# A change to a kernel

A Trainium2 kernel in raw Bass. Each change is traced through the code before it is run; then its result is given, and at the end why.

## The inputs

From the reference program:

~~~python
kernel_name = 'mk_gnn_ffn_d2_gnn_r32_bdd3d2'
~~~

The reference program's inputs, by name, type and shape:

~~~text
x: float32 [256, 512]
src: int32 [8192]
dst: int32 [8192]
L0_gnn_weight: float32 [512, 512]
L0_gnn_bias: float32 [512]
L0_ffn_g_w: float32 [64, 512]
L0_ffn_gate_bias: float32 [64]
L0_ffn_w1: float32 [66, 512, 64]
L0_ffn_w2: float32 [66, 64, 512]
L0_ffn_w3: float32 [66, 512, 64]
L1_gnn_W_l: float32 [512, 512]
L1_gnn_W_r: float32 [512, 512]
L1_gnn_b: float32 [512]
L1_ffn_ln_scale: float32 [512]
L1_ffn_ln_bias: float32 [512]
L1_ffn_shared_in_w: float32 [2048, 512]
L1_ffn_shared_out_w: float32 [512, 1024]
L1_ffn_shared_out_b: float32 [512]
L1_ffn_expert_in_w: float32 [2048, 512]
L1_ffn_expert_out_weight: float32 [8, 512, 1024]
L1_ffn_expert_out_bias: float32 [8, 512]
L1_ffn_group_gate_w: float32 [2, 512]
L1_ffn_expert_gate_w: float32 [8, 512]
L1_ffn_group_bias: float32 [2]
L1_ffn_expert_bias: float32 [8]
~~~

## The kernel

This version passes the check below. Parts that the changes do not touch are left out, as marked.

~~~python
from contextlib import ExitStack
import concourse.bass as bass
from concourse import mybir
F32 = mybir.dt.float32
F32R = mybir.dt.float32r
BF16 = mybir.dt.bfloat16
I32 = mybir.dt.int32
U32 = mybir.dt.uint32
ALU = mybir.AluOpType
ACT = mybir.ActivationFunctionType
AX = mybir.AxisListType
P = 128
TOKENS, FEATURES, EDGES = 256, 512, 8192
TILES = TOKENS // P
CHUNKS = FEATURES // P
EDGE_COLS = EDGES // P
LN_EPS = 1e-5
EXPERTS, TOP_K, PAIRS, ROUTED_PAIRS = 64, 6, 33, 32
UNITS, HIDDEN_CHUNKS, EXPERTS1, GROUPS = 16, 8, 8, 2
GATES1 = EXPERTS1 + GROUPS
SLOTS = 4
SLAB_W = 2048
PAIR_W = 1536
UNIT_W = 1024
GCN_SLAB = 0
PAIR_SLAB = 1
SAGE_R_SLAB = PAIR_SLAB + PAIRS
SAGE_L_SLAB = SAGE_R_SLAB + 1
IN_SLAB = SAGE_L_SLAB + 1
IN_SLABS = UNITS // 2
OUT_SLAB = IN_SLAB + IN_SLABS
OUT_SLABS = 2 + 2 * EXPERTS1
SLABS = OUT_SLAB + OUT_SLABS
HOT_COLS, HOT_BUFS = 4, 4
HOT_GROUPS = EDGE_COLS // HOT_COLS
ACT_GROUPS = 2
DVE_GROUPS = HOT_GROUPS - ACT_GROUPS
LOOP_FIRST, LOOP_ROUNDS = 3, 6
LOOP_END = LOOP_FIRST + LOOP_ROUNDS * SLOTS
BIG = 1e30
def slab_width(s):
    return PAIR_W if PAIR_SLAB <= s < SAGE_R_SLAB else SLAB_W
def used_value(s):
    return s + 1 if s < IN_SLAB else s + 1 - IN_SLABS
def build(nc, x_in, src_in, dst_in, gcn_w_in, gcn_b_in, pairs_in, gates_in, gate_bias_in,
          sage_r_in, sage_l_in, sage_b_in, ln_scale_in, ln_bias_in, units_in, outs_in, out_bias_in,
          gate1_bias_in, out):
    with ExitStack() as ctx:
        def sb(name, shape, dt=F32):
            return ctx.enter_context(nc.sbuf_tensor(name, shape, dt))
        def sem(name):
            return ctx.enter_context(nc.semaphore(name))
# ... lines 53 to 55 left out
        gates = sb("gates", [P, CHUNKS, P])
        gates_hi = sb("gates_hi", [P, CHUNKS, P], F32R)
# ... lines 58 to 65 left out
        iota_i = sb("iota_i", [P, TOKENS], I32)
        iota_b = sb("iota_b", [P, TOKENS, HOT_COLS], BF16)
# ... lines 68 to 72 left out
        ident_r = sb("ident_r", [P, P], F32R)
        edges_i = sb("edges_i", [P, 2, EDGE_COLS], I32)
        edges_b = sb("edges_b", [P, 2, EDGE_COLS], BF16)
        edges_f = sb("edges_f", [P, 2, ACT_GROUPS * HOT_COLS])
        hot_slots = range(2, SLOTS)
        hot = [raw[slot][:].bitcast(BF16).rearrange("p (b e n j) -> p b e n j", e=2, n=TOKENS, j=HOT_COLS)[:, b]
               for slot in hot_slots for b in range(HOT_BUFS // len(hot_slots))]
        count_t = sb("count_t", [P, TILES, TOKENS])
        both_ways = sb("both_ways", [P, TILES, TOKENS])
# ... lines 82 to 88 left out
        resid = sb("resid", [P, TILES, FEATURES])
        hot_act = [sb("hot_act", [P, 2, TOKENS, HOT_COLS], BF16),
                   resid[:].rearrange("p t f -> p (t f)").bitcast(BF16).rearrange("p (e n j) -> p e n j", e=2, j=HOT_COLS)]
        z = sb("z", [P, TILES, FEATURES])
        zT_hi = sb("zT_hi", [P, CHUNKS, TOKENS], F32R)
# ... lines 94 to 135 left out
        bank = [ctx.enter_context(nc.psum_tensor(f"bank{i}", [P, 512], F32)) for i in range(8)]
        y = bank[0:2]
        gate_ps = bank[2:4]
        up_ps = bank[4:6]
        misc = bank[6:8]
        pair_banks = [(gate_ps[0], up_ps[0]), (gate_ps[1], up_ps[1]), (y[0], y[1]), (misc[0], misc[1])]
        edges_in, x_in_s, consts_in = sem("edges_in"), sem("x_in"), sem("consts_in")
        raw_in = [sem(f"raw_in{i}") for i in range(SLOTS)]
        hi_done, gcn_lo_done, lo_done = sem("hi_done"), sem("gcn_lo_done"), sem("lo_done")
        slab_used = sem("slab_used")
        gates_hi_done, gates_lo_done = sem("gates_hi_done"), sem("gates_lo_done")
        pool_const, pool_chain, pad_done = sem("pool_const"), sem("pool_chain"), sem("pad_done")
        selectors_done = sem("selectors_done")
        x1_hi_done, x1_lo_done, x2_copied = sem("x1_hi_done"), sem("x1_lo_done"), sem("x2_copied")
        bias_added = sem("bias_added")
        var_ready, rstd_ready, z_ready = sem("var_ready"), sem("rstd_ready"), sem("z_ready")
        transposed, zT_hi_done, zT_lo_done = sem("transposed"), sem("zT_hi_done"), sem("zT_lo_done")
        affine_in, scaled = sem("affine_in"), sem("scaled")
        hot_ready, hot_used = sem("hot_ready"), sem("hot_used")
        edges_f_ready, distance_done, act_hot_ready = sem("edges_f_ready"), sem("distance_done"), sem("act_hot_ready")
        count_copied, count_flipped = sem("count_copied"), sem("count_flipped")
        deg_ready, dinv_ready = sem("deg_ready"), sem("dinv_ready")
        u_hi_done, u_lo_done = sem("u_hi_done"), sem("u_lo_done")
        u_ps_ready, gcn_ready = sem("u_ps_ready"), sem("gcn_ready")
        logitsT_ready, logitsT_copied = sem("logitsT_ready"), sem("logitsT_copied")
        logits_ready, max_ready, exp_ready = sem("logits_ready"), sem("max_ready"), sem("exp_ready")
        comb_ready, comb_hi_done, comb_lo_done = sem("comb_ready"), sem("comb_hi_done"), sem("comb_lo_done")
        combT_ps, combT_ready, rows_in = sem("combT_ps"), sem("combT_ready"), sem("rows_in")
        up_ready, silu_done, glu_done = sem("up_ready"), sem("silu_done"), sem("glu_done")
        spread, g_done, g_hi_done, g_lo_done = sem("spread"), sem("g_done"), sem("g_hi_done"), sem("g_lo_done")
        agg_ready = sem("agg_ready")
        sage_ready = sem("sage_ready")
        logits1_ready = sem("logits1_ready")
        exp1_in, exp1_done = sem("exp1_in"), sem("exp1_done")
        count1_ready, count1T_ps, count1T_ready = sem("count1_ready"), sem("count1T_ps"), sem("count1T_ready")
        shared_ready, expert_ready, added = sem("shared_ready"), sem("expert_ready"), sem("added")
        dve_chain = sem("dve_chain")
        result_ready, stored = sem("result_ready"), sem("stored")
        block = ctx.enter_context(nc.Block())
        def g_parts(p):
            return 2 if p == PAIRS - 1 else p % 2
        def tile_of(a, t):
            return a[:, :, t * P:(t + 1) * P]
        def low_wait(eng, s):
            eng.wait_ge(lo_done, s)
        @block.sync
        def _(sp):
            def load(slot, source, width):
                sp.dma_start(raw[slot][:, 0:width], source).then_inc(raw_in[slot], 16)
            sp.dma_start(edges_i[:, 0, :], src_in.rearrange("(p j) -> p j", p=P)).then_inc(edges_in, 16)
            sp.dma_start(edges_i[:, 1, :], dst_in.rearrange("(p j) -> p j", p=P)).then_inc(edges_in, 16)
            sp.dma_start(x[:], x_in.rearrange("(t p) f -> p t f", p=P)).then_inc(x_in_s, 16)
            load(0, gcn_w_in, SLAB_W)
            for s in range(PAIR_SLAB, 2 * SLOTS):
                if s == hot_slots[0]:
                    sp.wait_ge(hot_used, HOT_GROUPS)
                elif s == SLOTS:
                    sp.wait_ge(gcn_lo_done, 1)
                elif s > SLOTS:
                    low_wait(sp, s - SLOTS)
                load(s % SLOTS, pairs_in[s - PAIR_SLAB], PAIR_W)
            with sp.Fori(0, 6) as i:
                for j in range(SLOTS):
                    s = 2 * SLOTS + SLOTS * i + j
                    low_wait(sp, s - SLOTS)
                    load(j, pairs_in[bass.ds(s - PAIR_SLAB, 1), :, :].rearrange("a p w -> p (a w)"), PAIR_W)
            sp.wait_ge(deg_ready, TILES)
            sp.dma_start(ln_scale, ln_scale_in.partition_broadcast(P)).then_inc(affine_in, 16)
            sp.dma_start(ln_bias, ln_bias_in.partition_broadcast(P)).then_inc(affine_in, 16)
            for s in range(8 * SLOTS, 12 * SLOTS):
                low_wait(sp, s - SLOTS)
                if s < SAGE_R_SLAB:
                    load(s % SLOTS, pairs_in[s - PAIR_SLAB], PAIR_W)
                elif s == SAGE_R_SLAB:
                    load(s % SLOTS, sage_r_in, SLAB_W)
                elif s == SAGE_L_SLAB:
                    load(s % SLOTS, sage_l_in, SLAB_W)
                elif s < OUT_SLAB:
                    load(s % SLOTS, units_in[s - IN_SLAB], SLAB_W)
                else:
                    load(s % SLOTS, outs_in[s - OUT_SLAB], SLAB_W)
            with sp.Fori(0, 3) as i:
                for j in range(SLOTS):
                    s = 12 * SLOTS + SLOTS * i + j
                    low_wait(sp, s - SLOTS)
                    load(j, outs_in[bass.ds(s - OUT_SLAB, 1), :, :].rearrange("a p w -> p (a w)"), SLAB_W)
            for s in range(15 * SLOTS, SLABS):
                low_wait(sp, s - SLOTS)
                load(s % SLOTS, outs_in[s - OUT_SLAB], SLAB_W)
            for t in range(TILES):
                sp.wait_ge(result_ready, t + 1)
                sp.dma_start(out[t * P:(t + 1) * P, :], resid[:, t, :]).then_inc(stored, 16)
            sp.wait_ge(stored, 16 * TILES)
        @block.gpsimd
        def _(pool):
            chain = [0]
            def link(ins):
                chain[0] += 1
                ins.then_inc(pool_chain, 1)
                pool.wait_ge(pool_chain, chain[0])
            link(nc.gpsimd.iota(iota_i[:], [[1, TOKENS]], base=0, channel_multiplier=0))
            nc.gpsimd.tensor_copy(iota_b[:], iota_i[:].unsqueeze(2).to_broadcast([P, TOKENS, HOT_COLS])).then_inc(pool_const, 1)
            link(nc.gpsimd.memset(ident[:], 0.0))
            nc.gpsimd.affine_select(out=ident[:], in_=ident[:], compare_op=ALU.not_equal, fill=1.0, base=0,
                                    pattern=[[-1, P]], channel_multiplier=1).then_inc(pool_const, 1)
            link(nc.gpsimd.memset(minus_half[:], -0.5))
            nc.gpsimd.memset(gates[:], 0.0).then_inc(pad_done, 1)
            def inverse_roots(n):
                for t in range(TILES):
                    pool.wait_ge(var_ready, TILES * (n - 1) + t + 1)
                    nc.gpsimd.tensor_tensor(rstd[:, t:t + 1], var_eps[:, t:t + 1], minus_half[:, t:t + 1],
                                            ALU.pow).then_inc(rstd_ready, 1)
            inverse_roots(1)
            pool.wait_ge(hi_done, GCN_SLAB + 1)
            nc.gpsimd.tensor_tensor(w_lo[0][:], raw[0][:], w_hi[0][:].bitcast(F32), ALU.subtract).then_inc(gcn_lo_done, 1)
            nc.gpsimd.tensor_copy(iota_f[:], iota_i[:, 0:EXPERTS]).then_inc(pool_const, 1)
            link(nc.gpsimd.memset(diag[:], 0.0))
            nc.gpsimd.affine_select(out=diag[:], in_=diag[:], compare_op=ALU.not_equal, fill=1.0, base=0,
                                    pattern=[[P, TILES], [-1, TOKENS]], channel_multiplier=1).then_inc(pool_const, 1)
            link(nc.gpsimd.memset(pair_sel_f[:], 1.0))
            link(nc.gpsimd.affine_select(out=pair_sel_f[:, 0:64], in_=pair_sel_f[:, 0:64], compare_op=ALU.is_ge,
                                         fill=0.0, base=1, pattern=[[0, 64]], channel_multiplier=-1))
            link(nc.gpsimd.affine_select(out=pair_sel_f[:, 64:P], in_=pair_sel_f[:, 64:P], compare_op=ALU.is_ge,
                                         fill=0.0, base=-2, pattern=[[0, 64]], channel_multiplier=1))
            nc.gpsimd.tensor_copy(pair_sel[:], pair_sel_f[:]).then_inc(selectors_done, 1)
            nc.gpsimd.tensor_copy(ident_r[:], ident[:]).then_inc(selectors_done, 1)
            nc.gpsimd.memset(count1[:], 1.0).then_inc(pool_const, 1)
            pool.wait_ge(gates_hi_done, 1)
            nc.gpsimd.tensor_tensor(gates_lo[:], gates[:], gates_hi[:].bitcast(F32), ALU.subtract).then_inc(gates_lo_done, 1)
            pool.wait_ge(x_in_s, 16)
            pool.wait_ge(consts_in, 16 * 6)
            pool.wait_ge(hot_used, HOT_GROUPS)
            for t in range(TILES):
                nc.gpsimd.tensor_tensor(resid[:, t, :], x[:, t, :], gcn_b[:], ALU.add).then_inc(bias_added, 1)
            pool.wait_ge(deg_ready, TILES)
            nc.gpsimd.tensor_tensor(dinv[:], deg[:], minus_half[:], ALU.pow).then_inc(dinv_ready, 1)
            inverse_roots(2)
            inverse_roots(3)
            for t in range(TILES):
                pool.wait_ge(x2_copied, t + 1)
                nc.gpsimd.tensor_tensor(x[:, t, :], resid[:, t, :], sage_b[:], ALU.add).then_inc(bias_added, 1)
            inverse_roots(4)
        @block.scalar
        def _(act):
            act.dma_start(gcn_b[:], gcn_b_in.partition_broadcast(P)).then_inc(consts_in, 16)
            act.wait_ge(pad_done, 1)
            act.dma_start(gates[:, :, 0:EXPERTS + GATES1], gates_in).then_inc(consts_in, 16)
            nc.scalar.activation(table_load[:], minus_half[:], ACT.Copy)
            act.dma_start(gate_bias[:], gate_bias_in.partition_broadcast(P)).then_inc(consts_in, 16)
            act.dma_start(sage_b[:], sage_b_in.partition_broadcast(P)).then_inc(consts_in, 16)
            act.dma_start(gate1_bias[:], gate1_bias_in.partition_broadcast(P)).then_inc(consts_in, 16)
            act.dma_start(out_bias[:], out_bias_in).then_inc(consts_in, 16)
            def high(s, slot, width, used=None):
                act.wait_ge(raw_in[slot], (s - slot) * (16 // SLOTS) + 16)
                if used is not None:
                    act.wait_ge(slab_used, used)
                nc.scalar.activation(w_hi[slot][:, 0:width], raw[slot][:, 0:width], ACT.Copy).then_inc(hi_done, 1)
            def split_tile(n, t):
                act.wait_ge(transposed, TILES * n + t + 1)
                nc.scalar.activation(tile_of(zT_hi, t), misc[t][:].rearrange("p (c n) -> p c n", c=CHUNKS),
                                     ACT.Copy).then_inc(zT_hi_done, 1)
            def split_transposed(n):
                for t in range(TILES):
                    split_tile(n, t)
            def copy_logits(n):
                act.wait_ge(logitsT_ready, n)
                nc.scalar.activation(logitsT[:], misc[0][:, 0:TOKENS], ACT.Copy).then_inc(logitsT_copied, 1)
            high(0, 0, SLAB_W)
            split_transposed(0)
            act.wait_ge(consts_in, 16 * 6)
            nc.scalar.activation(gates_hi[:], gates[:], ACT.Copy).then_inc(gates_hi_done, 1)
            high(PAIR_SLAB, PAIR_SLAB, PAIR_W)
            act.wait_ge(pool_const, 1)
            act.wait_ge(edges_f_ready, 1)
            for n in range(ACT_GROUPS):
                for e in range(2):
                    for j in range(HOT_COLS):
                        col = n * HOT_COLS + j
                        last = nc.scalar.activation(hot_act[n][:, e, :, j], iota_b[:, :, 0], ACT.Abs,
                                                    bias=edges_f[:, e, col:col + 1], scale=-1.0)
                last.then_inc(distance_done, 1)
                act.wait_ge(distance_done, n + 1)
                nc.scalar.activation(hot_act[n][:], hot_act[n][:], ACT.Relu, bias=1.0, scale=-1.0).then_inc(act_hot_ready, 1)
            for t in range(TILES):
                act.wait_ge(hot_used, HOT_GROUPS)
                nc.scalar.activation(count_t[:, t, :], gate_ps[t][:, 0:TOKENS], ACT.Copy).then_inc(count_copied, 1)
            for t, ready in enumerate((u_ps_ready, slab_used)):
                act.wait_ge(ready, 1)
                act.wait_ge(dinv_ready, 1)
                nc.scalar.activation(u_hi[:, t, :], y[t][:], ACT.Copy, scale=dinv[:, t:t + 1]).then_inc(u_hi_done, 1)
            for s in range(PAIR_SLAB + 1, SLOTS):
                high(s, s, PAIR_W)
            split_transposed(1)
            copy_logits(1)
            def act_silu(k, q, source=None):
                act.wait_ge(up_ready, k + 1)
                nc.scalar.activation(silu[q][:], (source or gate_ps[q])[:, 0:TOKENS], ACT.Silu).then_inc(silu_done, 1)
            def act_g_high(k, q, dest=None):
                act.wait_ge(g_done, k + 1)
                nc.scalar.activation(g_hi[q][:] if dest is None else dest, g[q][:], ACT.Copy).then_inc(g_hi_done, 1)
            for t in range(TILES):
                act.wait_ge(max_ready, 1)
# ... lines 338 to 340 left out
            act.wait_ge(comb_ready, TILES)
            nc.scalar.activation(comb_parts[:, :, :, 0, :], comb_by_place, ACT.Copy).then_inc(comb_hi_done, 1)
            act_g_high(0, 0)
            act.wait_ge(combT_ps, 1)
            nc.scalar.activation(combT[:], misc[0][:, 0:TOKENS], ACT.Copy).then_inc(combT_ready, 1)
            act.wait_ge(combT_ready, 1)
            act.dma_start(comb_rows.bitcast(F32).rearrange("r (a n) -> r a n", n=TOKENS),
                          combT[:].bitcast(F32)).then_inc(rows_in, 16)
            act_silu(1, 1)
            high(4, 0, PAIR_W, used=1)
            act_g_high(1, 1)
            high(5, 1, PAIR_W, used=2)
            act_silu(2, 0)
            act_g_high(2, 0)
            high(6, 2, PAIR_W, used=3)
            with act.Fori(0, LOOP_ROUNDS) as i:
                for j in range(SLOTS):
                    p = SLOTS * i + (LOOP_FIRST + j)
                    act_silu(p, (LOOP_FIRST + j) % 2)
                    act_g_high(p, (LOOP_FIRST + j) % 2)
                    high(p + 4, (LOOP_FIRST + j) % SLOTS, PAIR_W, used=p + 1)
            for p in range(LOOP_END, PAIRS):
                act_silu(p, p % 2)
                act_g_high(p, p % 2, g_hi[g_parts(p)][:])
                if p < PAIRS - 2:
                    high(p + 4, (p + 4) % SLOTS, slab_width(p + 4), used=p + 1)
                if p < LOOP_END + TILES:
                    t = p - LOOP_END
                    nc.scalar.activation(x1_hi[:, t, :], resid[:, t, :], ACT.Copy).then_inc(x1_hi_done, 1)
            for s in (SAGE_L_SLAB, IN_SLAB):
                high(s, s % SLOTS, SLAB_W, used=used_value(s - SLOTS))
            for t in range(TILES):
                act.wait_ge(z_ready, 2 * TILES + t + 1)
                nc.scalar.activation(resid[:, t, :], y[t][:], ACT.Copy).then_inc(x2_copied, 1)
                split_tile(2, t)
            for b in range(2):
                act.wait_ge(agg_ready, b + 1)
                nc.scalar.activation(aggT_hi[:, 2 * b:2 * b + 2, :],
                                     gate_ps[b][:].rearrange("p (c n) -> p c n", c=2), ACT.Copy).then_inc(zT_hi_done, 1)
            high(IN_SLAB + 1, (IN_SLAB + 1) % SLOTS, SLAB_W, used=used_value(IN_SLAB - 3))
            for t, s in enumerate((IN_SLAB + 2, IN_SLAB + 3)):
                split_tile(3, t)
                high(s, s % SLOTS, SLAB_W, used=used_value(s - SLOTS))
            copy_logits(2)
            with act.Fori(0, IN_SLABS // SLOTS) as i:
                for j in range(SLOTS):
                    for v in range(2):
                        unit = (2 * SLOTS) * i + (2 * j + v)
                        act_silu(PAIRS + unit, (PAIRS + v) % 2, pair_banks[(2 * j + v) % 4][0])
                        act_g_high(PAIRS + unit, (PAIRS + v) % 2, hid_hi[:, bass.ds(unit * TOKENS, TOKENS)])
                    high(SLOTS * i + (IN_SLAB + SLOTS + j), (IN_SLAB + j) % SLOTS, SLAB_W)
            act.wait_ge(exp1_in, 1)
            nc.scalar.activation(p1[:], e1[:], ACT.Exp).then_inc(exp1_done, 1)
            high(12 * SLOTS, 0, SLAB_W, used=used_value(11 * SLOTS))
            act.wait_ge(count1T_ps, 1)
            nc.scalar.activation(count1T[:], misc[1][0:EXPERTS1 + 1, 0:TOKENS], ACT.Copy).then_inc(count1T_ready, 1)
            with act.Fori(0, 3) as i:
                for j in range(1, SLOTS + 1):
                    high(SLOTS * i + (12 * SLOTS + j), j % SLOTS, SLAB_W, used=SLOTS * i + used_value(11 * SLOTS + j))
            for s in range(15 * SLOTS + 1, SLABS):
                high(s, s % SLOTS, SLAB_W, used=used_value(s - SLOTS))
        @block.vector
        def _(dve):
            chain = [0]
            def link(ins):
                chain[0] += 1
                ins.then_inc(dve_chain, 1)
                dve.wait_ge(dve_chain, chain[0])
            def count(ins):
                chain[0] += 1
                ins.then_inc(dve_chain, 1)
                return chain[0]
            def done(value):
                dve.wait_ge(dve_chain, value)
            def norm_stats(source, t, factor=1.0, eps=LN_EPS):
                link(nc.vector.bn_stats(stats[:, t, :], source))
                link(nc.vector.bn_aggr(mean_var[:, t, :], stats[:, t, :]))
                nc.vector.tensor_scalar(var_eps[:, t:t + 1], mean_var[:, t, 1:2], factor, eps, ALU.mult,
                                        ALU.add).then_inc(var_ready, 1)
            def norm_apply(source, t, n):
                dve.wait_ge(rstd_ready, TILES * (n - 1) + t + 1)
                nc.vector.tensor_scalar(z[:, t, :], source, mean_var[:, t, 0:1], rstd[:, t:t + 1],
                                        ALU.subtract, ALU.mult).then_inc(z_ready, 1)
            def low(s, slot, width):
                dve.wait_ge(hi_done, s + 1)
                nc.vector.tensor_tensor(w_lo[slot][:, 0:width], raw[slot][:, 0:width],
                                        w_hi[slot][:, 0:width].bitcast(F32), ALU.subtract).then_inc(lo_done, 1)
            def low_transposed(n, tiles=range(TILES)):
                for t in tiles:
                    dve.wait_ge(zT_hi_done, TILES * (n if n < 3 else n + 1) + t + 1)
                    nc.vector.tensor_tensor(tile_of(zT_lo, t), misc[t][:].rearrange("p (c n) -> p c n", c=CHUNKS),
                                            tile_of(zT_hi, t).bitcast(F32), ALU.subtract).then_inc(zT_lo_done, 1)
            dve.wait_ge(edges_in, 32)
            link(nc.vector.tensor_copy(edges_b[:], edges_i[:]))
            def hot_group(group, b):
                nc.vector.tensor_tensor(
                    hot[b],
                    edges_b[:, :, group * HOT_COLS:(group + 1) * HOT_COLS].unsqueeze(2).to_broadcast([P, 2, TOKENS, HOT_COLS]),
                    iota_b[:].unsqueeze(1).to_broadcast([P, 2, TOKENS, HOT_COLS]), ALU.is_equal).then_inc(hot_ready, 1)
            dve.wait_ge(pool_const, 1)
            for b in range(HOT_BUFS):
                hot_group(b, b)
                if b == 0:
                    nc.vector.tensor_copy(edges_f[:], edges_i[:, :, DVE_GROUPS * HOT_COLS:]).then_inc(edges_f_ready, 1)
                if b == 1:
                    dve.wait_ge(x_in_s, 16)
                    for t in range(TILES):
                        norm_stats(x[:, t, :], t)
                elif b == 2:
                    for t in range(TILES):
                        norm_apply(x[:, t, :], t, 1)
            for group in range(HOT_BUFS, DVE_GROUPS):
                dve.wait_ge(hot_used, group - HOT_BUFS + 1)
                hot_group(group, group % HOT_BUFS)
                if group == HOT_BUFS + 1:
                    low_transposed(0)
            dve.wait_ge(pool_const, 4)
            for t in range(TILES):
                dve.wait_ge(count_copied, t + 1)
# ... lines 460 to 468 left out
            for t in range(TILES):
                dve.wait_ge(u_hi_done, t + 1)
                nc.vector.scalar_tensor_tensor(u_lo[:, t, :], y[t][:], dinv[:, t:t + 1], u_hi[:, t, :].bitcast(F32),
                                               ALU.mult, ALU.subtract).then_inc(u_lo_done, 1)
            low(PAIR_SLAB, PAIR_SLAB, PAIR_W)
            dve.wait_ge(bias_added, TILES)
            def add_gcn(t):
                dve.wait_ge(gcn_ready, t + 1)
                return nc.vector.scalar_tensor_tensor(resid[:, t, :], gate_ps[t][:], dinv[:, t:t + 1], resid[:, t, :],
                                                      ALU.mult, ALU.add)
# ... lines 479 to 485 left out
            low_transposed(1)
            low(PAIR_SLAB + 1, PAIR_SLAB + 1, PAIR_W)
            dve.wait_ge(logits_ready, 1)
            scores = misc[1][:, 0:TILES * P].rearrange("p (t e) -> p t e", e=P)[:, :, 0:EXPERTS]
# ... lines 490 to 541 left out
            def multiply(p, q):
                dve.wait_ge(silu_done, p + 1)
                nc.vector.tensor_tensor(glu[q][:], silu[q][:], up_ps[q][:, 0:TOKENS], ALU.mult).then_inc(glu_done, 1)
            def split_g(k, hi, lo, q):
                dve.wait_ge(g_hi_done, k + 1)
                nc.vector.tensor_tensor(lo, g[q][:], hi.bitcast(F32), ALU.subtract).then_inc(g_lo_done, 1)
            def weigh(p, q, parts=None):
                dve.wait_ge(spread, p)
                dve.wait_ge(glu_done, p)
                nc.vector.tensor_tensor(g[q][:], glu[q][:], misc[q][:, 0:TOKENS], ALU.mult).then_inc(g_done, 1)
                parts = q if parts is None else parts
                split_g(p, g_hi[parts][:], g_lo[parts][:], q)
# ... lines 554 to 610 left out
            nc.vector.tensor_tensor(
                logits1[:], misc[1][:, 0:TILES * P].rearrange("p (t e) -> p t e", e=P)[:, :, EXPERTS:EXPERTS + GATES1],
                gate1_bias[:].unsqueeze(1).to_broadcast([P, TILES, GATES1]), ALU.add).then_inc(logits1_ready, 1)
            with dve.Fori(0, IN_SLABS // SLOTS) as i:
                for j in range(SLOTS):
# ... lines 616 to 631 left out
            def spread_group(a, t):
                return a[:, t, :].unsqueeze(2).to_broadcast([P, GROUPS, EXPERTS1 // GROUPS])
            def by_group(a, t):
                return a[:, t, 0:EXPERTS1].rearrange("p (g e) -> p g e", g=GROUPS)
# ... lines 636 to 643 left out
            link(nc.vector.reciprocal(exp_rec[:], exp_sum[:]))
            link(nc.vector.tensor_tensor(p1[:], p1[:], exp_rec[:].unsqueeze(2).to_broadcast([P, TILES, EXPERTS1]), ALU.mult))
            link(nc.vector.tensor_scalar(group_pen[:], group_on[:], -1.0, None, ALU.add))
            for t in range(TILES):
# ... lines 648 to 651 left out
            for t in range(TILES):
                link(nc.vector.tensor_tensor(hits1[:, t, :, :],
                                             iota_f[:, 0:EXPERTS1].unsqueeze(1).to_broadcast([P, 2, EXPERTS1]),
                                             top_f[:, t, 0:2].unsqueeze(2).to_broadcast([P, 2, EXPERTS1]), ALU.is_equal))
            dve.wait_ge(pool_const, 5)
            nc.vector.tensor_tensor(count1[:, :, 0:EXPERTS1], hits1[:, :, 0, :], hits1[:, :, 1, :],
                                    ALU.add).then_inc(count1_ready, 1)
# ... lines 659 to 661 left out
            link(nc.vector.tensor_tensor(comb1[:], p1[:], count1[:, :, 0:EXPERTS1], ALU.mult))
            link(nc.vector.tensor_tensor(comb1[:], comb1[:], exp_rec[:].unsqueeze(2).to_broadcast([P, TILES, EXPERTS1]),
                                         ALU.mult))
            for s in (OUT_SLAB + 3, OUT_SLAB + 4, OUT_SLAB + 5):
                low(s, s % SLOTS, SLAB_W)
            for t in range(TILES):
                dve.wait_ge(shared_ready, t + 1)
                nc.vector.tensor_tensor(resid[:, t, :], resid[:, t, :], pair_banks[0][t][:], ALU.add).then_inc(added, 1)
            def add_expert(e, q, signal):
                for t in range(TILES):
                    if t == 0:
                        dve.wait_ge(expert_ready, e + 1)
                    else:
                        dve.wait_ge(slab_used, 2 * e + used_value(OUT_SLAB + 3))
                    dve.wait_ge(added, TILES * e + (t + 1))
                    nc.vector.scalar_tensor_tensor(resid[:, t, :], pair_banks[1 - q][t][:],
                                                   comb1[:, t, bass.ds(e, 1)], resid[:, t, :],
                                                   ALU.mult, ALU.add).then_inc(signal, 1)
            with dve.Fori(0, 3) as i:
                for q in range(2):
                    for v in range(2):
                        n = 2 + 2 * q + v
                        low(SLOTS * i + (12 * SLOTS + n), n % SLOTS, SLAB_W)
                    add_expert(2 * i + q, q, added)
            add_expert(EXPERTS1 - 2, 0, added)
            add_expert(EXPERTS1 - 1, 1, result_ready)
        @block.tensor
        def _(pe):
            def product(dest, left, right, start, stop):
                (lh, ll), (rh, rl) = left, right
                nc.tensor.matmul(dest, lh, rh, start=start, stop=False)
                nc.tensor.matmul(dest, lh, rl, start=False, stop=False)
                return nc.tensor.matmul(dest, ll, rh, start=False, stop=stop)
            def parts(a, index):
                return a[0][index], a[1][index]
            def keep_clock(dest, n):
                for _ in range(n):
                    nc.tensor.matmul(dest[:], gates_hi[:, 0, :], gates_hi[:].rearrange("p c n -> p (c n)"),
                                     start=True, stop=True)
            def transpose_tile(n, t):
                pe.wait_ge(z_ready, TILES * n + t + 1)
                for c in range(CHUNKS):
                    last = nc.tensor.transpose(misc[t][:, c * P:(c + 1) * P], z[:, t, c * P:(c + 1) * P], ident[:])
                last.then_inc(transposed, 1)
            def transpose_tokens(n):
                for t in range(TILES):
                    transpose_tile(n, t)
            activ, agg = (zT_hi, zT_lo), (aggT_hi, aggT_lo)
            def slab_wait(s):
                pe.wait_ge(hi_done, s + 1)
                low_wait(pe, s)
            def dense_tile(dest, left, slot, t, signal, chunks=range(CHUNKS)):
                for c in chunks:
                    last = product(dest[:], parts(left, (slice(None), c, slice(t * P, (t + 1) * P))),
                                   (w_hi[slot][:, c * FEATURES:(c + 1) * FEATURES],
                                    w_lo[slot][:, c * FEATURES:(c + 1) * FEATURES]), c == 0, c == CHUNKS - 1)
                if signal is not None:
                    last.then_inc(signal, 1)
            def gate_and_up(slot, offset, banks):
                for k, dest in enumerate(banks):
                    for c in range(CHUNKS):
                        at = offset + (k * CHUNKS + c) * P
                        last = product(dest[:, 0:TOKENS], (w_hi[slot][:, at:at + P], w_lo[slot][:, at:at + P]),
                                       parts(activ, (slice(None), c, slice(None))), c == 0, c == CHUNKS - 1)
                last.then_inc(up_ready, 1)
            def count_group(columns, start=False, stop=False):
                for j in range(HOT_COLS):
                    for t in range(TILES):
                        last = nc.tensor.matmul(gate_ps[t][:, 0:TOKENS], columns[:, 0, t * P:(t + 1) * P, j],
                                                columns[:, 1, :, j], start=start and j == 0,
                                                stop=stop and j == HOT_COLS - 1)
                last.then_inc(hot_used, 1)
            def count_act_group(n):
                pe.wait_ge(act_hot_ready, n + 1)
                count_group(hot_act[n], stop=n == ACT_GROUPS - 1)
            for group in range(DVE_GROUPS):
                if group == HOT_BUFS - 1:
                    pe.wait_ge(pool_const, 2)
                    transpose_tokens(0)
                elif group == HOT_BUFS + 2:
                    pe.wait_ge(zT_hi_done, 2)
                    pe.wait_ge(zT_lo_done, 2)
                    pe.wait_ge(hi_done, GCN_SLAB + 1)
                    pe.wait_ge(gcn_lo_done, 1)
                    dense_tile(y[0], activ, 0, 0, None, chunks=range(2))
                elif group == DVE_GROUPS - 4:
                    count_act_group(0)
                pe.wait_ge(hot_ready, group + 1)
                count_group(hot[group % HOT_BUFS], start=group == 0)
            count_act_group(1)
            dense_tile(y[0], activ, 0, 0, None, chunks=range(2, 3))
            for t in range(TILES):
                pe.wait_ge(count_copied, TILES)
                for s in range(TILES):
                    last = nc.tensor.transpose(up_ps[t][:, s * P:(s + 1) * P], count_t[:, s, t * P:(t + 1) * P], ident[:])
                last.then_inc(count_flipped, 1)
            dense_tile(y[0], activ, 0, 0, u_ps_ready, chunks=range(3, CHUNKS))
            dense_tile(y[1], activ, 0, 1, slab_used)
            pe.wait_ge(deg_ready, TILES)
            for s in range(TILES):
                for part, ready in ((u_hi, u_hi_done), (u_lo, u_lo_done)):
                    pe.wait_ge(ready, s + 1)
                    for t in range(TILES):
                        last_part = s == TILES - 1 and part is u_lo
                        done = nc.tensor.matmul(gate_ps[t][:], adj[:, s, t * P:(t + 1) * P], part[:, s, :],
                                                start=s == 0 and part is u_hi, stop=last_part)
                        if last_part:
                            done.then_inc(gcn_ready, 1)
            pe.wait_ge(gates_hi_done, 1)
            keep_clock(y[0], 16)
            transpose_tile(1, 0)
# ... lines 773 to 776 left out
            def router(parts_made):
                pe.wait_ge(zT_hi_done, parts_made)
                pe.wait_ge(zT_lo_done, parts_made)
                for c in range(CHUNKS):
                    last = product(misc[0][:, 0:TOKENS], parts((gates_hi, gates_lo), (slice(None), c, slice(None))),
                                   parts(activ, (slice(None), c, slice(None))), c == 0, c == CHUNKS - 1)
                last.then_inc(logitsT_ready, 1)
            def router_flip(n):
                pe.wait_ge(logitsT_copied, n)
                for t in range(TILES):
                    last = nc.tensor.transpose(misc[1][:, t * P:(t + 1) * P], logitsT[:, t * P:(t + 1) * P], ident[:])
                last.then_inc(logits_ready, 1)
            router(4)
            def pair_in(p, slot, q):
                slab_wait(p + PAIR_SLAB)
                gate_and_up(slot, 0, (gate_ps[q], up_ps[q]))
            def pair_spread(p, q):
                nc.tensor.matmul(misc[q][:, 0:TOKENS], pair_sel[:], comb_rows[:, bass.ds((p - 1) * TOKENS, TOKENS)],
                                 start=True, stop=True).then_inc(spread, 1)
            def pair_out(p, slot, q, start=False, stop=False):
                pe.wait_ge(g_lo_done, p + 1)
                for t in range(TILES):
                    last = product(y[t][:], (g_hi[q][:, t * P:(t + 1) * P], g_lo[q][:, t * P:(t + 1) * P]),
                                   (w_hi[slot][:, 2 * FEATURES:PAIR_W], w_lo[slot][:, 2 * FEATURES:PAIR_W]), start, stop)
                last.then_inc(slab_used, 1)
                return last
            router_flip(1)
            pair_in(0, PAIR_SLAB, 0)
            pair_in(1, 2, 1)
            pe.wait_ge(comb_hi_done, 1)
            pe.wait_ge(comb_lo_done, 1)
            for t in range(TILES):
                last = nc.tensor.transpose(misc[0][:, t * P:(t + 1) * P],
                                           comb_parts[:, t].rearrange("p k part a -> p (k part a)").bitcast(F32), ident[:])
            last.then_inc(combT_ps, 1)
            pair_out(0, 1, 0, start=True)
            pair_in(2, 3, 0)
# ... lines 814 to 822 left out
            with pe.Fori(0, LOOP_ROUNDS) as i:
                for j in range(SLOTS):
                    p = SLOTS * i + (LOOP_FIRST + j)
                    slot = (LOOP_FIRST + j + PAIR_SLAB) % SLOTS
                    q = (LOOP_FIRST + j) % 2
                    pair_in(p + 1, (slot + 1) % SLOTS, 1 - q)
# ... lines 829 to 851 left out
            for b in range(2):
                for c in (2 * b, 2 * b + 1):
                    for s in range(TILES):
                        at = (c % 2) * TOKENS
                        last = nc.tensor.matmul(gate_ps[b][:, at:at + TOKENS], z[:, s, c * P:(c + 1) * P],
                                                count_t[:, s, :], start=s == 0, stop=s == TILES - 1)
                last.then_inc(agg_ready, 1)
            pe.wait_ge(zT_lo_done, 6)
            r_slot, l_slot = SAGE_R_SLAB % SLOTS, SAGE_L_SLAB % SLOTS
# ... lines 861 to 884 left out
            def hidden(unit, t):
                at = unit * TOKENS + t * P
                return hid_hi[:, at:at + P], hid_lo[:, at:at + P]
            def out_half(first_unit, dest, s, slot, half, stop=True, ready=None, between=None):
                slab_wait(s + half)
                for t in range(TILES):
# ... lines 891 to 895 left out
                    if t == 0 and ready is not None:
                        last.then_inc(ready, 1)
                    if t == 0 and between is not None:
                        between()
                last.then_inc(slab_used, 1)
            def expert_half(s, slot, q, half, between=None):
                out_half(HIDDEN_CHUNKS, pair_banks[1 - q], s, slot, half, ready=expert_ready if half == 1 else None,
                         between=between)
            def flip_counts():
                pe.wait_ge(count1_ready, 1)
                for n in range(TILES):
                    last = nc.tensor.transpose(misc[1][:, n * P:(n + 1) * P], count1[:, n, :], ident[:])
                last.then_inc(count1T_ps, 1)
            def add_biases(dest):
                pe.wait_ge(count1T_ready, 1)
                for t in range(TILES):
                    nc.tensor.matmul(dest[t][:], count1T[:, t * P:(t + 1) * P], out_bias[:], start=False,
                                     stop=True).then_inc(shared_ready, 1)
# ... lines 914 to 930 left out
_OUT = ((TOKENS, FEATURES), "float32")
def _slabs(**a):
    import numpy as np
    def chunks(w):
        k, n = w.shape
        return w.reshape(k // P, P, n).transpose(1, 0, 2).reshape(P, -1)
    def pair_in(w):
        return w.reshape(PAIRS, 2, CHUNKS, P, 64).transpose(0, 3, 2, 1, 4).reshape(PAIRS, P, -1)
    def units(w):
        return w.reshape(2, HIDDEN_CHUNKS, P, CHUNKS, P).transpose(1, 4, 0, 3, 2).reshape(HIDDEN_CHUNKS, P, -1)
    def outs(w):
        e = w.shape[0]
        return w.transpose(0, 2, 1).reshape(e, 2, CHUNKS, P, FEATURES).transpose(0, 1, 3, 2, 4).reshape(2 * e, P, -1)
# ... lines 944 to 959 left out
def kernel(**inputs):
# ... lines 961 to 965 left out
    for name, a in _slabs(**{k: np.asarray(v) for k, v in inputs.items()}).items():
        a = np.ascontiguousarray(a)
        arrays[f"in_{name}"] = a
        args.append(nc.dram_tensor(f"in_{name}", a.shape, mybir.dt.from_np(a.dtype), kind="ExternalInput").ap())
    args.append(nc.dram_tensor("out", _OUT[0], mybir.dt.from_np(np.dtype(_OUT[1])), kind="ExternalOutput").ap())
# ... lines 971 to 973 left out
~~~

## The check

Each version is built for the chip and then run in the instruction-level simulator with its race detector on. The run must end, and the outputs must be finite and agree with the reference within bounds. A version can fail by a data race, a semaphore race, a deadlock, NaN or inf, wrong values, a read of memory that it has not written, or a refusal by the build. The simulator fills memory that was never written with NaN and refuses most reads of bytes that still belong to an earlier tile.

## Change 1, to the kernel above

~~~diff
--- before.py
+++ after.py
@@ -151,6 +151,7 @@
         var_ready, rstd_ready, z_ready = sem("var_ready"), sem("rstd_ready"), sem("z_ready")
         transposed, zT_hi_done, zT_lo_done = sem("transposed"), sem("zT_hi_done"), sem("zT_lo_done")
         affine_in, scaled = sem("affine_in"), sem("scaled")
+        iota_b_done = sem("iota_b_done")
         hot_ready, hot_used = sem("hot_ready"), sem("hot_used")
         edges_f_ready, distance_done, act_hot_ready = sem("edges_f_ready"), sem("distance_done"), sem("act_hot_ready")
         count_copied, count_flipped = sem("count_copied"), sem("count_flipped")
@@ -183,7 +184,6 @@
             def load(slot, source, width):
                 sp.dma_start(raw[slot][:, 0:width], source).then_inc(raw_in[slot], 16)
             sp.dma_start(edges_i[:, 0, :], src_in.rearrange("(p j) -> p j", p=P)).then_inc(edges_in, 16)
-            sp.dma_start(edges_i[:, 1, :], dst_in.rearrange("(p j) -> p j", p=P)).then_inc(edges_in, 16)
             sp.dma_start(x[:], x_in.rearrange("(t p) f -> p t f", p=P)).then_inc(x_in_s, 16)
             load(0, gcn_w_in, SLAB_W)
             for s in range(PAIR_SLAB, 2 * SLOTS):
@@ -233,8 +233,7 @@
                 chain[0] += 1
                 ins.then_inc(pool_chain, 1)
                 pool.wait_ge(pool_chain, chain[0])
-            link(nc.gpsimd.iota(iota_i[:], [[1, TOKENS]], base=0, channel_multiplier=0))
-            nc.gpsimd.tensor_copy(iota_b[:], iota_i[:].unsqueeze(2).to_broadcast([P, TOKENS, HOT_COLS])).then_inc(pool_const, 1)
+            nc.gpsimd.iota(iota_i[:], [[1, TOKENS]], base=0, channel_multiplier=0).then_inc(pool_const, 1)
             link(nc.gpsimd.memset(ident[:], 0.0))
             nc.gpsimd.affine_select(out=ident[:], in_=ident[:], compare_op=ALU.not_equal, fill=1.0, base=0,
                                     pattern=[[-1, P]], channel_multiplier=1).then_inc(pool_const, 1)
@@ -277,6 +276,7 @@
             inverse_roots(4)
         @block.scalar
         def _(act):
+            act.dma_start(edges_i[:, 1, :], dst_in.rearrange("(p j) -> p j", p=P)).then_inc(edges_in, 16)
             act.dma_start(gcn_b[:], gcn_b_in.partition_broadcast(P)).then_inc(consts_in, 16)
             act.wait_ge(pad_done, 1)
             act.dma_start(gates[:, :, 0:EXPERTS + GATES1], gates_in).then_inc(consts_in, 16)
@@ -300,22 +300,27 @@
             def copy_logits(n):
                 act.wait_ge(logitsT_ready, n)
                 nc.scalar.activation(logitsT[:], misc[0][:, 0:TOKENS], ACT.Copy).then_inc(logitsT_copied, 1)
-            high(0, 0, SLAB_W)
-            split_transposed(0)
-            act.wait_ge(consts_in, 16 * 6)
-            nc.scalar.activation(gates_hi[:], gates[:], ACT.Copy).then_inc(gates_hi_done, 1)
-            high(PAIR_SLAB, PAIR_SLAB, PAIR_W)
-            act.wait_ge(pool_const, 1)
-            act.wait_ge(edges_f_ready, 1)
-            for n in range(ACT_GROUPS):
+            def distances(n):
                 for e in range(2):
                     for j in range(HOT_COLS):
                         col = n * HOT_COLS + j
                         last = nc.scalar.activation(hot_act[n][:, e, :, j], iota_b[:, :, 0], ACT.Abs,
                                                     bias=edges_f[:, e, col:col + 1], scale=-1.0)
                 last.then_inc(distance_done, 1)
+            def act_hot_group(n):
                 act.wait_ge(distance_done, n + 1)
                 nc.scalar.activation(hot_act[n][:], hot_act[n][:], ACT.Relu, bias=1.0, scale=-1.0).then_inc(act_hot_ready, 1)
+            act.wait_ge(iota_b_done, 1)
+            act.wait_ge(edges_f_ready, 1)
+            distances(0)
+            high(0, 0, SLAB_W)
+            split_transposed(0)
+            act_hot_group(0)
+            act.wait_ge(consts_in, 16 * 6)
+            nc.scalar.activation(gates_hi[:], gates[:], ACT.Copy).then_inc(gates_hi_done, 1)
+            distances(1)
+            act_hot_group(1)
+            high(PAIR_SLAB, PAIR_SLAB, PAIR_W)
             for t in range(TILES):
                 act.wait_ge(hot_used, HOT_GROUPS)
                 nc.scalar.activation(count_t[:, t, :], gate_ps[t][:, 0:TOKENS], ACT.Copy).then_inc(count_copied, 1)
@@ -430,6 +435,8 @@
                     dve.wait_ge(zT_hi_done, TILES * (n if n < 3 else n + 1) + t + 1)
                     nc.vector.tensor_tensor(tile_of(zT_lo, t), misc[t][:].rearrange("p (c n) -> p c n", c=CHUNKS),
                                             tile_of(zT_hi, t).bitcast(F32), ALU.subtract).then_inc(zT_lo_done, 1)
+            dve.wait_ge(pool_const, 1)
+            nc.vector.tensor_copy(iota_b[:], iota_i[:].unsqueeze(2).to_broadcast([P, TOKENS, HOT_COLS])).then_inc(iota_b_done, 1)
             dve.wait_ge(edges_in, 32)
             link(nc.vector.tensor_copy(edges_b[:], edges_i[:]))
             def hot_group(group, b):
@@ -437,7 +444,7 @@
                     hot[b],
                     edges_b[:, :, group * HOT_COLS:(group + 1) * HOT_COLS].unsqueeze(2).to_broadcast([P, 2, TOKENS, HOT_COLS]),
                     iota_b[:].unsqueeze(1).to_broadcast([P, 2, TOKENS, HOT_COLS]), ALU.is_equal).then_inc(hot_ready, 1)
-            dve.wait_ge(pool_const, 1)
+            dve.wait_ge(iota_b_done, 1)
             for b in range(HOT_BUFS):
                 hot_group(b, b)
                 if b == 0:
@@ -744,7 +751,7 @@
                     pe.wait_ge(hi_done, GCN_SLAB + 1)
                     pe.wait_ge(gcn_lo_done, 1)
                     dense_tile(y[0], activ, 0, 0, None, chunks=range(2))
-                elif group == DVE_GROUPS - 4:
+                elif group == DVE_GROUPS - 5:
                     count_act_group(0)
                 pe.wait_ge(hot_ready, group + 1)
                 count_group(hot[group % HOT_BUFS], start=group == 0)
~~~

### Trace

1. Hunks in order.
 - New semaphore `iota_b_done`.
 - SP loses the DMA of `edges_i[:, 1, :]`.
 - Pool: `iota` into `iota_i` now carries `pool_const` instead of a `link`; its copy into `iota_b` goes away.
 - ACT: issues the `edges_i[:, 1, :]` DMA first, still adding 16 to `edges_in`.
 - ACT: `distances(n)` and `act_hot_group(n)` are split out and reordered around `high(0, ...)`, `split_transposed(0)`, `gates_hi` and `high(PAIR_SLAB, ...)`.
 - DVE: waits `pool_const` 1, writes `iota_b`, increments `iota_b_done`.
 - DVE: the wait before the first `hot_group` becomes `iota_b_done` 1.
 - PE: `count_act_group(0)` moves from `DVE_GROUPS - 4` to `DVE_GROUPS - 5`.

2. Edge loads. Both DMAs still write disjoint halves of `edges_i` and add 16 each. `dve.wait_ge(edges_in, 32)` needs the sum of both, so no partial mix meets it. The Trainium skill's DMA page says that only the full count means landed data, and 32 is the full count. Issuing from ACT is a legal HWDGE path.

3. `iota_i` and `pool_const`. The increments are now iota 1, ident 2, `iota_f` 3, diag 4, `count1` 5: the same totals as before. PE waits 2 for `ident`, DVE waits 4 for diag and 5 for `count1`, all unchanged. Could Pool's later `tensor_copy(iota_f[:], iota_i[:, 0:EXPERTS])` read before the iota is complete? `inverse_roots(1)` waits on `var_ready`, which DVE raises only after `dve.wait_ge(pool_const, 1)`. Could `affine_select` supply that 1 instead? It follows a memset's completion wait on the same Pool queue, behind the iota, so the iota's increment comes first. Closed. Pool's `chain` list counts itself, so dropping one link leaves 1, 2, 3... consistent.

4. `iota_b`. The DVE copy reads int32 SBUF and writes bf16 SBUF as [P, 256, 4]; values 0 to 255 are exact in bf16. DVE's reads follow `dve.wait_ge(iota_b_done, 1)`; ACT's reads follow `act.wait_ge(iota_b_done, 1)`. `edges_f` is written after `edges_in` 32, and ACT waits `edges_f_ready`. Closed.

5. ACT order and deadlock. `distances(0)` needs DVE through `hot_group(0, 0)` and the `edges_f` copy, which need only Pool's iota and the edge DMAs. `high(0)` then gives `hi_done` 1. `split_transposed(0)` needs `transposed` 1 and 2, issued by PE at group 3 after `hot_ready` 1 to 3 and `z_ready`. DVE's `norm_apply` needs `rstd_ready`, and Pool raises that before waiting on `hi_done`. DVE group 4 waits `hot_used` 1 and group 5 waits 2; `low_transposed(0)` waits `zT_hi_done`, which ACT gives. No cycle. `high(1)` still gives `hi_done` 2, so slab numbering holds.

6. ACT buffers. `hot_act[0]` is its own tensor. The Relu for n=0 waits `distance_done` 1, the one for n=1 waits 2, each after eight Abs writes. `hot_act[1]` lies in `resid`; Pool writes `resid` only after `pool.wait_ge(hot_used, HOT_GROUPS)`, that is 16, which includes `count_act_group(1)`. Closed. The `misc` banks are read by `split_tile` after `transposed`, as their wait says.

7. PE move. HOT_GROUPS = 64 / 4 = 16, ACT_GROUPS = 2, DVE_GROUPS = 14. `count_group` ends with `last.then_inc(hot_used, 1)` for DVE groups and ACT groups alike. DVE reuses a buffer after `dve.wait_ge(hot_used, group - HOT_BUFS + 1)`, which means "groups 0 to group-4 are read" only while no ACT group is counted.
 - First trip, group 4: waits 1, buffer 0, last read by group 0, whose increment is the first. Right.
 - Middle, group 8: waits 5, buffer 0, last read by group 4, the fifth increment. Right.
 - Group 12: waits 9, buffer 0, last read by group 8, the ninth increment. Right.
 - Group 13, the last: waits 10, buffer 13 % 4 = 1, last read by group 9.

8. Which increment is the tenth? Before the change, `count_act_group(0)` ran at group 10, so groups 0 to 9 gave 1 to 10 and the ACT group gave 11: the wait of 10 covered group 9 exactly. After it, `elif group == DVE_GROUPS - 5` fires at group 9, ahead of group 9's own `count_group`. Groups 0 to 8 give 1 to 9, ACT group 0 gives 10, DVE group 9 gives 11. The wait for 10 is therefore met by matmuls on `hot_act[0]`, before group 9's eight matmuls on `hot[1]`.

9. Does another line order them? DVE from group 6 to 13 has only the `hot_used` waits; `low_transposed(0)` lies back at group 5. PE's group 9 waits `hot_ready` 10, which orders DVE's write of group 9 before the read but says nothing of group 13's write. Buffer `hot[1]` is the second half of `raw[2]`: 2048 bf16, or 4096 bytes per partition. DVE group 13 writes all of it while PE may be reading columns 0 to 3 of group 9. After the tenth increment PE goes straight into those matmuls if `hot_ready` is 10. Nothing in the printed code closes this pair, and the write and read are on different engines.

10. Remaining places. The accumulate flags stay right: `start` only for group 0, `stop` only for ACT group 1; the sums over groups commute in counts. `count_act_group(0)` at group 9 waits `act_hot_ready` 1, which ACT can give, so no hang. The waits of 16 on SP, Pool and ACT still cover all groups. `_slabs`, `kernel` and `out_half` are partly left out; the changes do not touch them.

11. Weighing. One fault stands: the write of `hot[1]` by DVE group 13 is unordered with PE's read of it for group 9, since the tenth `hot_used` increment now belongs to the ACT group. The missing order exists on every schedule, though damaged counts would depend on timing. The increments all come from PE in a fixed order, so a semaphore race is less apt than a data race. The forecast is that the race detector reports the overlapping accesses to `raw[2]`.

Verdict before the run: it fails with a data race (chance of passing: 4 in 100).

### Result

The version failed with a data race.

~~~text
RaceCondition: Single-core race (core 0)
WRITE(raw2) without proper synchronization with prior op READ(raw2) which is PE instruction #96, but this WRITE is only synchronized with PE instructions through #94.
Prior Instruction I-1483 :  PE Matmult out=[dt.float32@bank3_set:[[512, 128], [1, 256]]] in=[dt.bfloat16@raw2_set+3072:[[4096, 128], [4, 256]], dt.bfloat16@raw2_set+2560:[[4096, 128], [4, 128]]] start_tensor_calc=False stop_tensor_calc=False tile_size=(128, 128) tile_position=(0, 0) 
Current Instruction I-721 : DVE TensorTensor wait:S[hot_used]>=10 out=[dt.bfloat16@raw2_set+2048:[[4096, 128], [1, 2048]]] in=[dt.bfloat16@edges_b_set+52:[[128, 128], [64, 2], [0, 256], [1, 4]], dt.bfloat16@iota_b_set:[[1024, 128], [0, 2], [1, 1024]]] op=AluOpType.is_equal  update:S[hot_ready]++1
  Fil
~~~

## Trying a fix

Step 8 found this fault. PE #96 is group 9's read of `raw2`, instruction 721 is DVE group 13's write (`edges_b` offset 52), and its wait of 10 reaches only #94. Group 13 must wait for 11, which keeps the ACT group's new place on PE.

~~~diff
--- before.py
+++ after.py
@@ -458,5 +458,5 @@
                         norm_apply(x[:, t, :], t, 1)
             for group in range(HOT_BUFS, DVE_GROUPS):
-                dve.wait_ge(hot_used, group - HOT_BUFS + 1)
+                dve.wait_ge(hot_used, group - HOT_BUFS + (2 if group - HOT_BUFS >= DVE_GROUPS - 5 else 1))
                 hot_group(group, group % HOT_BUFS)
                 if group == HOT_BUFS + 1:
~~~

Groups 4 to 12 keep waits of 1 to 9, each equal to the increment of the buffer's last reader. Group 13 waits 11, which PE raises after group 9's last matmul. PE reaches it with `hot_ready` 10 and `act_hot_ready` 1, neither of which needs group 13, so no cycle arises. The remaining risk is a second fault that this race hid, perhaps in the reordered ACT work or beside left-out lines. Chance of passing: 93 in 100.

The patched version passed the check.

The run confirms that waiting for 11 removes the race and exposes no second fault in the simulator; the patched version was not run on a chip. The patch cures the fault: 11 is the increment of group 9, so no order beyond the needed one is added, and no part of the change is given up. The literal `DVE_GROUPS - 5` now stands in both the DVE wait and the PE loop, so the two have to be changed together.

## Why change 1 failed

The rule comes from the code: unless something else orders the write after the last read, a reuse wait must count the last reader's increment, and `count_group` adds to the same counter for DVE and ACT groups. Before the change the ACT group ran ahead of group 10 and gave the eleventh increment, so the awaited tenth still meant group 9. The Trainium skill's page "Trainium Architecture — The Big Picture" calls unsynchronised concurrent access to the same memory a real hazard, so a chip could read group 13's columns as group 9's and miscount edges; not run.

The trace in hindsight. Steps 8 and 9 decided it, and both hold: one recounts which matmul group gives the tenth `hot_used` increment, the other finds no line that orders the write. The pass of the patched version leaves the ACT reordering, the DVE `iota_b` copy and the moved edge DMA in place without a simulator complaint, though no run tested any of them alone; it says nothing of a chip. No deciding step rested on left-out lines.

To carry over. When a group of instructions that increments a shared counter is moved or added, recount which instruction gives each awaited value, up to the last buffer reuse, since a wait can then be met before the reader it stood for has run.
